# A change to a kernel

A Trainium2 kernel in raw Bass. Each change is traced through the code before it is run; then its result is given, and at the end why.

## The inputs

The reference program's inputs, by name, type and shape:

~~~text
L0_attn_input_tensor: float32 [8, 512, 256]
L0_attn_ln_gamma: float32 [256]
L0_attn_ln_beta: float32 [256]
L0_attn_W_in: float32 [256, 1160]
L0_attn_b_in: float32 [1160]
L0_attn_A_log: float32 [8]
L0_attn_D_skip: float32 [8]
L0_attn_dt_bias: float32 [8]
L0_attn_W_out: float32 [512, 256]
L0_attn_b_out: float32 [256]
L0_ffn_Wq: float32 [256, 256]
L0_ffn_bq: float32 [256]
L0_ffn_Wk: float32 [256, 256]
L0_ffn_bk: float32 [256]
L0_ffn_Wv: float32 [256, 256]
L0_ffn_bv: float32 [256]
L0_ffn_Wo: float32 [256, 256]
L0_ffn_bo: float32 [256]
L0_ffn_router_w: float32 [256, 1]
L0_ffn_router_b: float32 [1]
L0_ffn_W1: float32 [4, 256, 1024]
L0_ffn_b1: float32 [4, 1024]
L0_ffn_W2: float32 [4, 1024, 256]
L0_ffn_b2: float32 [4, 256]
L0_ffn_ln1_g: float32 [256]
L0_ffn_ln1_b: float32 [256]
L0_ffn_ln2_g: float32 [256]
L0_ffn_ln2_b: float32 [256]
~~~

## The kernel

This version passes the check below. Parts that the changes do not touch are left out, as marked.

~~~python
import concourse.bass as bass
from concourse import mybir
from contextlib import ExitStack
FP32 = mybir.dt.float32
BF16 = mybir.dt.bfloat16
I32 = mybir.dt.int32
U32 = mybir.dt.uint32
ALU = mybir.AluOpType
ACT = mybir.ActivationFunctionType
AX = mybir.AxisListType
P = 128
B, T, D = 8, 512, 256
NT = T // P
TILES = B * NT
KD = D // P
H, HD = 16, 16
UH = P // HD
PARTS = 3
PAIRS_Q = (0, 0, 1, 1, 0, 2)
PAIRS_K = (0, 1, 0, 1, 2, 0)
KS = len(PAIRS_Q) * HD
KM = KS + PARTS
# ... lines 23 to 26 left out
E, FF = 4, 1024
ETILES = TILES + E - 1
TAIL = E * P
REGION = B * T + TAIL
EPS = 1e-5
def wait(eng, sem, value):
    if not isinstance(value, int) or value > 0:
        eng.wait_ge(sem, value)
def settle(core, eng):
# ... lines 36 to 39 left out
    else:
        eng.tensor_tensor(cell, core.ones[0:1, 0:1], core.ones[0:1, 0:1], ALU.mult)
class Steps:
    def __init__(self, eng, sem, base):
        self.eng, self.sem, self.at = eng, sem, base
    def then(self, ins, core=None):
        ins.then_inc(self.sem, 1)
        self.at = self.at + 1
        self.eng.wait_ge(self.sem, self.at)
        if core:
            settle(core, core.nc.vector)
class Core:
    def __init__(self, nc, ctx, ins, out):
        self.nc, self.ctx, self.i, self.out = nc, ctx, ins, out
        self.psum = ctx.enter_context(nc.psum_tensor("psum", [P, 8, 512], FP32))
        self.bank = [self.psum[:, n] for n in range(8)]
# ... lines 56 to 60 left out
        self.rows_dram = dram("max_rows", [2, PARTS, UH * NT, P], BF16)
# ... lines 62 to 72 left out
        self.e_num = self.sb("e_num", [P, E])
        self.e_row = self.sb("e_row", [P, E])
        self.seen = self.sb("seen", [P, NT + 1, E])
# ... lines 76 to 79 left out
    def sb(self, name, shape, dt=FP32, ctx=None):
        return (ctx or self.ctx).enter_context(self.nc.sbuf_tensor(name, shape, dt))
    def sem(self, name, ctx=None):
        return (ctx or self.ctx).enter_context(self.nc.semaphore(name))
def row(vector):
    return vector.unsqueeze(0).to_broadcast([P, vector.shape[0]])
def constants(core):
    nc, c = core.nc, core
    with ExitStack() as ctx:
# ... lines 89 to 93 left out
        def _(dve):
            nc.vector.memset(c.seen[:], 0.0)
            dve.wait_ge(numbered, 1)
            nc.vector.tensor_copy(c.e_num[:], c.e_i[:]).then_inc(made, 1)
            dve.wait_ge(made, 1)
            nc.vector.tensor_scalar(c.e_row[:], c.e_num[:], float(REGION), None, ALU.mult)
# ... lines 100 to 114 left out
def project(core):
    nc, c, d = core.nc, core, core.i
    with ExitStack() as ctx:
        sb = lambda name, shape, dt=FP32: core.sb(name, shape, dt, ctx)
# ... lines 119 to 132 left out
        stats = sb("stats", [P, 2, NT, 6])
        mv = sb("mv", [P, 2, NT, 2])
        ve = sb("ve", [P, 2, NT])
        rstd = sb("rstd", [P, 2, NT])
# ... lines 137 to 158 left out
        dve_step = sem("dve_step")
# ... lines 160 to 166 left out
        def _(sp):
# ... lines 168 to 177 left out
            def batch(b, i, p):
                sp.wait_ge(xn_ready, b + 1)
                sp.dma_start(xn_tiles[b], xn[:, p]).then_inc(xn_out[p], 16)
                if not isinstance(b, int) or b + 2 < B:
                    sp.dma_start(x[:, p], x_tiles[b + 2]).then_inc(x_in[p], 16)
                sp.wait_ge(tn_taken, 2 * b + 2)
                sp.dma_start(c.nxT_dram[:, :, bass.ts(b, T)].rearrange("k p t -> p k t"),
# ... lines 185 to 205 left out
        def _(dve):
# ... lines 207 to 209 left out
            for k in range(KD):
                ins = nc.vector.tensor_scalar(wdt[:, k], wdt[:, k], g_ln[:, k:k + 1], None, ALU.mult)
            ins.then_inc(w_in, 16)
            def batch(b, i, p):
                step = Steps(dve, dve_step, STEPS * b)
                dve.wait_ge(x_in[p], 16 * (i + 1))
                for half, (src, dst) in enumerate(((x, xn), (xn, nx))):
                    for t in range(NT):
                        ins = nc.vector.bn_stats(stats[:, half, t], src[:, p, t])
                    step.then(ins, core)
                    for t in range(NT):
                        ins = nc.vector.bn_aggr(mv[:, half, t], stats[:, half, t])
                    step.then(ins)
                    nc.vector.tensor_scalar(ve[:, half], mv[:, half, :, 1], EPS, None, ALU.add).then_inc(ln_var, 1)
                    dve.wait_ge(ln_rstd, 2 * b + half + 1)
                    if half == 0:
# ... lines 226 to 228 left out
                    for t in range(NT):
                        ins = nc.vector.tensor_scalar(dst[:, p, t], src[:, p, t], mv[:, half, t, 0:1],
                                                      rstd[:, half, t:t + 1], ALU.subtract, ALU.mult)
                    step.then(ins)
                    nc.vector.tensor_copy(ve[:, half, 0:1], ve[:, half, 0:1]).then_inc(xn_ready if half == 0 else nx_ready, 1)
            def rests(b):
                for j in range(4):
# ... lines 236 to 239 left out
                    nc.vector.tensor_tensor(rest[:, j], full[:, j], parts[:, j, 0], ALU.subtract).then_inc(rest_ready, 1)
                    dve.wait_ge(rest_ready, 8 * b + 2 * j + 2)
                    nc.vector.tensor_copy(parts[:, j, 1], rest[:, j]).then_inc(mid_ready, 1)
                for half in range(2):
                    dve.wait_ge(v_ready, 2 * b + half + 1)
                    if half == 0:
                        wait(dve, v_out, 16 * b)
                    nc.vector.tensor_tensor(
                        v[:, 2 * half:2 * half + 2, :, 0:HD],
                        c.bank[6 + half][:].rearrange("p (t h e) -> p t h e", t=2, h=H),
                        bv[:].rearrange("p (h e) -> p h e", h=H).unsqueeze(1).to_broadcast([P, 2, H, HD]),
# ... lines 251 to 261 left out
        def _(pool):
            def powers(b):
                for half in range(2):
                    pool.wait_ge(ln_var, 2 * b + half + 1)
                    nc.gpsimd.tensor_tensor(rstd[:, half], ve[:, half], c.neg_half[:, 0:NT], ALU.pow).then_inc(ln_rstd, 1)
            def lows(b):
                for j in range(4):
                    pool.wait_ge(mid_ready, 4 * b + j + 1)
                    nc.gpsimd.tensor_tensor(parts[:, j, 2], rest[:, j], parts[:, j, 1], ALU.subtract).then_inc(low_ready, 1)
# ... lines 271 to 276 left out
        def _(pe):
            pe.wait_ge(w_in, WEIGHTS)
            def batch(b, p):
                for n, src in enumerate((xn, nx)):
                    pe.wait_ge((xn_ready, nx_ready)[n], b + 1)
                    for k in range(KD):
# ... lines 283 to 286 left out
                        for t in range(NT):
                            ins = nc.tensor.transpose(c.bank[k][:, bass.ts(t, P)], src[:, p, t, bass.ts(k, P)], c.ident[:])
                        ins.then_inc(t_ready, 1)
                pe.wait_ge(t_taken, 2 * b + 2)
                for j in range(4):
                    w = (wq, wk)[j % 2]
                    wait(pe, full_ready, 4 * b - 3 + j)
                    for k in range(KD):
                        ins = nc.tensor.matmul(c.bank[2 + j][:], w[:, k, bass.ts(j // 2, P)], xnT[:, k],
                                               start=k == 0, stop=k == KD - 1)
                    ins.then_inc(qk_ready, 1)
                for half in range(2):
                    wait(pe, v_taken, 2 * b - 1 + half)
                    for t in (2 * half, 2 * half + 1):
                        for k in range(KD):
                            ins = nc.tensor.matmul(c.bank[6 + half][:, bass.ts(t % 2, D)], xnT[:, k, bass.ts(t, P)],
# ... lines 303 to 305 left out
                for t in range(NT):
                    for k in range(KD):
                        ins = nc.tensor.matmul(c.bank[0][:, bass.ts(t, HEADS)], nxT[:, p, k, bass.ts(t, P)],
# ... lines 309 to 316 left out
        def _(act):
            act.wait_ge(w_in, WEIGHTS)
            def batch(b, i, p):
                for n in range(2):
                    for k in range(KD):
                        act.wait_ge(t_ready, 4 * b + 2 * n + k + 1)
                        if n == 0:
                            if k == 0:
                                wait(act, v_ready, 2 * b)
                            nc.scalar.copy(xnT[:, k], c.bank[k][:]).then_inc(t_taken, 1)
                        else:
                            if k == 0:
                                wait(act, nxT_out[p], 16 * i)
                                wait(act, dt_ready, b - 1)
                            nc.scalar.copy(nxT[:, p, k], c.bank[k][:]).then_inc(tn_taken, 1)
                for j in range(4):
                    act.wait_ge(qk_ready, 4 * b + j + 1)
                    wait(act, rest_ready, 8 * b - 6 + 2 * j)
                    nc.scalar.activation(full[:, j], c.bank[2 + j][:], ACT.Identity,
                                         bias=(bq, bk)[j % 2][:, j // 2:j // 2 + 1]).then_inc(full_ready, 1)
                act.wait_ge(dt_ready, b + 1)
                nc.scalar.copy(c.dt_all[:, bass.ts(b, NT)], c.bank[0][:, 0:NT * HEADS].rearrange("p (t h) -> p t h", t=NT)).then_inc(dt_taken, 1)
            batch(0, 0, 0)
            with act.Fori(0, B // 2 - 1) as i:
# ... lines 341 to 348 stand in the diff
    def __init__(self, b, first=False, last=False, tail=False):
        kept = [(s, j) for s, js in JOBS.items() for j in js
                if not (first and j[-1] == "-") and not (last and j[-1] == "+") and not (tail and j[-1] != "-")]
        start = 1 if first else JOBS_B * (b - 1) + 6
        if tail:
            start = JOBS_B * (B - 1) + 5
        self.of = {s: [(j, start + n) for n, (s2, j) in enumerate(kept) if s2 == s] for s in range(STEPS_B)}
def attend(core):
    nc, c, d = core.nc, core, core.i
    with ExitStack() as ctx:
        sb = lambda name, shape, dt=FP32: core.sb(name, shape, dt, ctx)
        sem = lambda name: core.sem(name, ctx)
        qs = sb("q_stack", [P, 4, UH, T], BF16)
        ks = sb("k_stack", [P, 4, UH, T], BF16)
        v = sb("v_tiles", [P, 2, NT, H * 2 * HD])
        probs = sb("probs", [P, 2, 4, T])
        nmax = sb("nmax", [P, 2, UH * NT])
        nrow = sb("nrow", [UH * NT, P])
        nrest = sb("nrest", [UH * NT, P])
        nparts = sb("nparts", [UH * NT, PARTS, P], BF16)
# ... lines 369 to 373 left out
        bo, g1, b1, rw = (sb(n, [P, D]) for n in ("bo", "g1", "b1", "rw"))
        rb = sb("rb", [P, 1])
        xnb = sb("xnb", [P, 2, NT, D])
        res = sb("res", [P, NT, D])
        norm = sb("norm", [P, NT, D])
        x1 = sb("x1", [P, NT, D])
        stats = sb("stats1", [P, NT, 6])
        mv = sb("mv1", [P, NT, 2])
        ve = sb("ve1", [P, NT])
        rstd = sb("rstd1", [P, NT])
        kt = sb("kt", [P, NT])
        keys, fl, above, pos = (sb(n, [P, NT]) for n in ("keys", "fl", "above", "pos"))
        whole = sb("whole", [P, NT], I32)
        hot = sb("hot", [P, NT, E])
        at = sb("at", [P, NT, E])
        idx = sb("idx", [P, NT], U32)
        junk = sb("junk", [1, 2])
        product = sb("product", [P, NT, D])
        w_in = sem("w_in1")
        set_up = sem("set_up")
        stack_in = [sem(f"stack_in{n}") for n in range(4)]
        v_in = [sem(f"v_in{n}") for n in range(2)]
        xn_in = [sem(f"xn_in{n}") for n in range(2)]
        rows_in = [sem(f"rows_in{n}") for n in range(2)]
        s1_ready = sem("s1_ready")
        max_done = sem("max_done")
        s2_ready = sem("s2_ready")
        exp_done = sem("exp_done")
        pv_done = sem("pv_done")
        oT_ready = sem("oT_ready")
        job_ready = sem("job_ready")
        job_taken = sem("job_taken")
        group_done = sem("group_done")
        aT_ready = sem("aT_ready")
# ... lines 408 to 413 left out
        ve_ready = sem("ve_ready")
# ... lines 415 to 417 left out
        hot_ready = sem("hot_ready")
# ... lines 419 to 422 left out
        dve_step = sem("dve_step1")
# ... lines 424 to 428 left out
        def _(sp):
            def stack(b, hf, p):
                for dst, pairs, n in ((qs, PAIRS_Q, 0), (ks, PAIRS_K, 1)):
                    for r, part in enumerate(pairs):
                        sp.dma_start(dst[HD * r:HD * r + HD, 2 * p + hf],
                                     c.parts_dram[n, b, hf, part].rearrange("(h e) t -> e h t", e=HD)
                                     ).then_inc(stack_in[2 * p + hf], 16)
# ... lines 436 to 442 left out
            sp.dma_start(rw[:], row(d["L0_ffn_router_w"].rearrange("d o -> (d o)"))).then_inc(w_in, 16)
            with nc.allow_non_contiguous_dma(reason="one number"):
                sp.dma_start(rb[:], row(d["L0_ffn_router_b"])).then_inc(w_in, 16)
            stack(0, 1, 0)
            rest(0, 0)
            def body(b, p):
                wait(sp, s2_ready, 32 * b - 16)
                stack(b + 1, 0, 1 - p)
                wait(sp, s2_ready, 32 * b)
                stack(b + 1, 1, 1 - p)
                wait(sp, res_done, 2 * b)
                rest(b + 1, 1 - p)
            body(0, 0)
            with sp.Fori(0, (B - 2) // 2) as i:
                body(2 * i + 1, 1)
                body(2 * i + 2, 0)
# ... lines 459 to 483 stand in the diff
                if s == 0:
                    pe.wait_ge(v_in[p], 16 * (q + 1))
                if k == 0:
                    wait(pe, oT_ready, 4 * b + s // 4)
                for j in range(4):
                    ins = nc.tensor.matmul(c.bank[6][32 * j:32 * j + 32], v[:, p, k, bass.ts(s // 4 * 4 + j, 32)],
                                           probs[:, s % 2, j], start=k == 0, stop=k == 3)
                ins.then_inc(pv_done, 1)
            def job(name, n, b):
                wait(pe, job_taken, n)
                if name[:2] == "OT":
                    g = 4 * b + int(name[2]) - (4 if name[-1] == "-" else 0)
                    pe.wait_ge(oT_ready, g + 1)
                    for t in range(NT):
                        ins = nc.tensor.transpose(c.bank[7][:, bass.ts(t, P)], oT[:, int(name[2]) % 2, bass.ts(t, P)], c.ident[:])
                elif name[:2] == "aT":
                    k = int(name[2])
                    pe.wait_ge(group_done, 4 * b)
                    for t in range(NT):
                        ins = nc.tensor.transpose(c.bank[7][:, bass.ts(t, P)], attn[:, t, bass.ts(k, P)], c.ident[:])
                elif name[:2] == "Wo":
                    half = int(name[2])
                    pe.wait_ge(aT_ready, 2 * b)
                    for t in (2 * half, 2 * half + 1):
                        for k in range(KD):
                            ins = nc.tensor.matmul(c.bank[7][:, bass.ts(t % 2, D)], aT[:, k, bass.ts(t, P)], wo[:, k],
                                                   start=k == 0, stop=k == KD - 1)
                elif name == "cnt-":
                    pe.wait_ge(hot_ready, b)
                    rows = c.bank[7][:, 0:NT * E]
                    nc.tensor.matmul(rows, c.upper[:], hot[:].rearrange("p t e -> p (t e)"), start=True, stop=False)
                    ins = nc.tensor.matmul(rows, c.ones[:], c.seen[:, 0:NT].rearrange("p t e -> p (t e)"), start=False, stop=True)
                else:
                    hf = int(name[3])
                    u = 2 * b + 1 if hf else 2 * b + 2
                    pe.wait_ge(max_done, UH * NT * (u + 1))
                    ins = nc.tensor.transpose(c.bank[7][0:UH * NT, 0:P], nmax[:, hf], c.ident[:])
                ins.then_inc(job_ready, 1)
# ... lines 522 to 542 stand in the diff
            with pe.Fori(0, (B - 2) // 2) as i:
                body(2 * i + 1, 1, i)
                body(2 * i + 2, 0, i + 1)
            body(B - 1, 1, B // 2 - 1, last=True)
            pv(B - 1, 1, B // 2 - 1, STEPS_B - 1)
            jobs = Jobs(B, tail=True)
            for s in range(STEPS_B):
                for name, n in jobs.of[s]:
                    job(name, n, B)
        @block.scalar
        def _(act):
            def job(name, n, b):
                if name[:2] in ("OT", "Wo", "cn"):
                    return
                act.wait_ge(job_ready, n + 1)
                if name[:2] == "aT":
                    nc.scalar.copy(aT[:, int(name[2])], c.bank[7][:]).then_inc(job_taken, 1)
                    act.wait_ge(job_taken, n + 1)
                    nc.scalar.copy(junk[0:1, 0:1], junk[0:1, 0:1]).then_inc(aT_ready, 1)
                else:
                    u = 2 * b + 1 if name[3] == "1" else 2 * b + 2
                    wait(act, rows_made, u)
                    nc.scalar.copy(nrow[:], c.bank[7][0:UH * NT, 0:P]).then_inc(job_taken, 1)
            def out_copy(g, half):
                act.wait_ge(pv_done, 4 * (g + 1))
                wait(act, group_done, g - 1)
                nc.scalar.copy(oT[:, half], c.bank[6][:]).then_inc(oT_ready, 1)
            act.wait_ge(set_up, 2)
            job("neg0+", 0, -1)
            def body(b, first=False, last=False):
                jobs = Jobs(b, first, last)
                for s in range(STEPS_B):
                    wait(act, pv_done, 16 * b + s - 1)
                    for pair in range(2):
                        act.wait_ge(s2_ready, 2 * (16 * b + s) + pair + 1)
                        nc.scalar.activation(probs[:, s % 2, 2 * pair:2 * pair + 2], c.psum[:, 2 + 2 * pair:4 + 2 * pair],
                                             ACT.Exp, scale=SCALE).then_inc(exp_done, 1)
                    if s % 4 == 0 and not (first and s == 0):
                        out_copy(4 * b + s // 4 - 1, (s // 4 - 1) % 2)
                    for name, n in jobs.of[s]:
                        job(name, n, b)
            body(0, first=True)
            with act.Fori(0, (B - 2) // 2) as i:
                body(2 * i + 1)
                body(2 * i + 2)
            body(B - 1, last=True)
            out_copy(4 * B - 1, 1)
            jobs = Jobs(B, tail=True)
            for s in range(STEPS_B):
                for name, n in jobs.of[s]:
                    job(name, n, B)
        @block.vector
# ... lines 595 to 603 stand in the diff
            def group(name, n, b):
                g = int(name[2])
                dve.wait_ge(job_ready, n + 1)
                o = c.bank[7].rearrange("p (t j e) -> p t j e", t=NT, j=4)
                nc.vector.reciprocal(rsum[:], o[:, :, :, HD]).then_inc(recip_done, 1)
                dve.wait_ge(recip_done, 4 * b + g + 1 - (4 if name[-1] == "-" else 0))
                nc.vector.tensor_tensor(
                    attn[:, :, bass.ts(g, 4 * HD)].rearrange("p t (j e) -> p t j e", j=4),
                    o[:, :, :, 0:HD], rsum[:].unsqueeze(3).to_broadcast([P, NT, 4, HD]), ALU.mult).then_inc(job_taken, 1)
                dve.wait_ge(job_taken, n + 1)
                nc.vector.tensor_copy(junk[0:1, 0:1], junk[0:1, 0:1]).then_inc(group_done, 1)
            def job(name, n, b, p):
                if name[:2] == "OT":
                    group(name, n, b)
                elif name[:2] == "Wo":
                    half = int(name[2])
                    dve.wait_ge(job_ready, n + 1)
                    dve.wait_ge(xnb_ready, b)
                    nc.vector.tensor_tensor(res[:, 2 * half:2 * half + 2], c.bank[7].rearrange("p (t e) -> p t e", t=2),
                                            xnb[:, 1 - p, 2 * half:2 * half + 2], ALU.add).then_inc(job_taken, 1)
                    dve.wait_ge(job_taken, n + 1)
                    nc.vector.tensor_copy(junk[0:1, 0:1], junk[0:1, 0:1]).then_inc(res_done, 1)
                elif name == "cnt-":
                    step = Steps(dve, dve_step, CHAIN * b - 4)
                    dve.wait_ge(job_ready, n + 1)
                    nc.vector.tensor_tensor(at[:], c.bank[7][:, 0:NT * E].rearrange("p (t e) -> p t e", t=NT),
                                            c.e_row[:].unsqueeze(1).to_broadcast([P, NT, E]), ALU.add).then_inc(job_taken, 1)
                    dve.wait_ge(job_taken, n + 1)
                    step.then(nc.vector.tensor_tensor(at[:], at[:], hot[:], ALU.mult))
                    step.then(nc.vector.tensor_reduce(pos[:], at[:], axis=AX.X, op=ALU.add))
# ... lines 634 to 693 stand in the diff
                body(2 * i + 2, 0)
            body(B - 1, 1, last=True)
# ... lines 696 to 710 stand in the diff
                    ord_ = 4
                pool.wait_ge(job_taken, ord_ + 1)
                wait(pool, rows_in[hf], 16 * b)
                step.then(nc.gpsimd.tensor_tensor(nparts[:, 0], nrow[:], c.ones[0:UH * NT], ALU.mult))
                step.then(nc.gpsimd.tensor_tensor(nrest[:], nrow[:], nparts[:, 0], ALU.subtract))
                step.then(nc.gpsimd.tensor_tensor(nparts[:, 1], nrest[:], c.ones[0:UH * NT], ALU.mult))
                nc.gpsimd.tensor_tensor(nparts[:, 2], nrest[:], nparts[:, 1], ALU.subtract).then_inc(rows_made, 1)
                pool.wait_ge(rows_made, u + 1)
                settle(core, nc.gpsimd)
                pool.dma_start(c.rows_dram[hf].rearrange("a r q -> r a q"), nparts[:]).then_inc(rows_out, 16)
                pool.wait_ge(rows_out, 16 * (u + 1))
                settle(core, nc.gpsimd)
                pool.dma_start(qs[KS:KM, 2 * p + hf].rearrange("a h t -> a (h t)"),
                               c.rows_dram[hf].rearrange("a r q -> a (r q)")).then_inc(rows_in[hf], 16)
            def add_bias(b, p, q):
                pool.wait_ge(xn_in[p], 16 * (q + 1))
                nc.gpsimd.tensor_tensor(xnb[:, p], xnb[:, p], bo[:].unsqueeze(1).to_broadcast([P, NT, D]),
                                        ALU.add).then_inc(xnb_ready, 1)
            def finish(b):
                pool.wait_ge(ve_ready, b + 1)
                nc.gpsimd.tensor_tensor(rstd[:], ve[:], c.neg_half[:, 0:NT], ALU.pow).then_inc(rstd_ready, 1)
                pool.wait_ge(norm_ready, b + 1)
                wait(pool, scattered, 16 * NT * b)
                nc.gpsimd.tensor_tensor(x1[:], norm[:], g1[:].unsqueeze(1).to_broadcast([P, NT, D]), ALU.mult).then_inc(x1_ready, 1)
                pool.wait_ge(x1_ready, 2 * b + 1)
                nc.gpsimd.tensor_tensor(x1[:], x1[:], b1[:].unsqueeze(1).to_broadcast([P, NT, D]), ALU.add).then_inc(x1_ready, 1)
            def scatter(b):
# ... lines 738 to 740 left out
                nc.gpsimd.tensor_copy(idx[:], c.pos_i[:, bass.ts(b, NT)]).then_inc(idx_done, 1)
# ... lines 742 to 744 left out
                for t in range(NT):
                    pool.indirect_dma_start(c.xg_dram, bass.IndirectOffsetOnAxis(ap=idx[:, t:t + 1], axis=0),
                                            x1[:, t], None).then_inc(scattered, 16)
            rows(0, 0, 0, 0)
            def body(b, p, q, first=False, last=False):
                rows(2 * b + 1, b, 1, p)
                add_bias(b, p, q)
                if not first:
                    finish(b - 1)
                if not last:
                    rows(2 * b + 2, b + 1, 0, 1 - p)
                if not first:
                    scatter(b - 1)
            body(0, 0, 0, first=True)
# ... lines 759 to 761 left out
            body(B - 1, 1, B // 2 - 1, last=True)
            finish(B - 1)
            scatter(B - 1)
            pool.wait_ge(scattered, 16 * NT * B)
def tables(core):
    nc, c = core.nc, core
    with ExitStack() as ctx:
        sb = lambda name, shape, dt=FP32: core.sb(name, shape, dt, ctx)
# ... lines 770 to 779 left out
        first = sb("first", [P, ETILES])
        past = sb("past", [P, E, ETILES])
        which = sb("which", [P, ETILES])
# ... lines 783 to 796 left out
        def _(pe):
            nc.tensor.matmul(c.bank[0][:, 0:E], c.ones[:], c.seen[:, NT], start=True, stop=True).then_inc(counted, 1)
# ... lines 799 to 807 left out
        def _(dve):
            v = nc.vector
            step = Steps(dve, step_sem, 0)
# ... lines 811 to 816 left out
            step.then(v.tensor_scalar(caps_i[:], caps_i[:], -P, None, ALU.bitwise_and))
            step.then(v.tensor_copy(caps[:], caps_i[:]))
            step.then(v.tensor_scalar(skip[:], caps[:], -1.0, float(REGION), ALU.mult, ALU.add))
# ... lines 820 to 823 left out
            step.then(v.tensor_copy(first[:], first_i[:]))
            for e in range(1, E):
                ins = v.tensor_scalar(past[:, e], first[:], start[:, e:e + 1], None, ALU.is_ge)
# ... lines 827 to 829 left out
            for e in range(1, E):
                step.then(v.tensor_scalar(past[:, e], past[:, e], skip[:, e - 1:e], None, ALU.mult))
                step.then(v.tensor_tensor(first[:], first[:], past[:, e], ALU.add))
            step.then(v.tensor_copy(c.row_i[:], first[:]))
            step.then(v.tensor_copy(pos[:], c.pos_i[:]))
            for e in range(1, E):
                ins = v.tensor_scalar(beyond[:, e], pos[:], float(e * REGION), skip[:, e - 1:e], ALU.is_ge, ALU.mult)
            step.then(ins)
            for e in range(1, E):
                step.then(v.tensor_tensor(pos[:], pos[:], beyond[:, e], ALU.subtract))
            step.then(v.tensor_copy(c.pos_y[:], pos[:]))
def experts(core):
    nc, c, d = core.nc, core, core.i
    with ExitStack() as ctx:
        sb = lambda name, shape, dt=FP32: core.sb(name, shape, dt, ctx)
# ... lines 845 to 855 left out
        res = sb("res_e", [P, D])
        sum_ = sb("sum_e", [P, D])
        stats, mv = sb("stats_e", [P, 6]), sb("mv_e", [P, 2])
        ve, rstd = sb("ve_e", [P, 1]), sb("rstd_e", [P, 1])
        norm = sb("norm_e", [P, 2, D])
# ... lines 861 to 867 left out
        dve_step = sem("step_e")
# ... lines 869 to 882 left out
        def _(sp):
# ... lines 884 to 896 left out
            def body(i, n, j):
                more = not isinstance(i, int) or i + 3 < ETILES
                if more:
                    r_in = first_row(i + 3)
                    wait(sp, dve_step, 4 * i - 3)
# ... lines 902 to 908 left out
        def _(pe):
            def x_transposed(i, n, j):
                pe.wait_ge(xg_in[n], 16 * (j + 1))
                wait(pe, x_tk, i)
                for k in range(KD):
                    ins = nc.tensor.transpose(c.bank[0][:, bass.ts(k, P)], xg[:, n, bass.ts(k, P)], c.ident[:])
                ins.then_inc(x_t, 1)
            def up(i, n):
# ... lines 917 to 919 left out
                for m in range(NH):
                    for k in range(KD):
                        ins = nc.tensor.matmul(c.bank[1 + m], xgT[:, n % 2, k], w1[:, bass.ds(e, 1), k, bass.ts(m, 512)],
                                               start=k == 0, stop=k == KD - 1)
                    ins.then_inc(h_mm, 1)
            def h_transposed(i):
                for m in range(2):
                    pe.wait_ge(h_sb, 2 * i + 1 + m)
                    wait(pe, h_tk, 2 * i - 1 + m)
                    for k in range(4):
                        ins = nc.tensor.transpose(c.bank[3 + m][:, bass.ts(k, P)], h[:, bass.ts(4 * m + k, P)], c.ident[:])
# ... lines 931 to 942 left out
            def body(i, n, j):
                h_transposed(i)
                if not isinstance(i, int) or i + 1 < ETILES:
                    up(i + 1, n + 1)
                if not isinstance(i, int) or i + 2 < ETILES:
# ... lines 948 to 951 left out
        def _(act):
            act.wait_ge(w_in, 16 * 18)
            def x_copy(i, n):
                act.wait_ge(x_t, i + 1)
                wait(act, h_mm, 2 * i - 2)
                nc.scalar.copy(xgT[:, n % 2], c.bank[0][:, 0:KD * P].rearrange("p (k q) -> p k q", k=KD)).then_inc(x_tk, 1)
            x_copy(0, 0)
            def body(i, n, j):
                if not isinstance(i, int) or i + 1 < ETILES:
# ... lines 961 to 968 left out
        def _(dve):
            dve.wait_ge(w_in, 16 * 18)
            def bias(i):
                e = dve.value_load(c.which_i[0:1, bass.ds(i, 1)], min_val=0, max_val=E - 1)
                for m in range(NH):
                    dve.wait_ge(h_mm, 2 * i + 1 + m)
                    wait(dve, h_t, 2 * i - 1 + m)
                    nc.vector.tensor_tensor(h[:, bass.ts(m, 512)].unsqueeze(1), c.bank[1 + m].unsqueeze(1),
                                            b1[:, bass.ds(e, 1), bass.ts(m, 512)], ALU.add).then_inc(h_sb, 1)
            def tail(i, n):
                e = dve.value_load(c.which_i[0:1, bass.ds(i, 1)], min_val=0, max_val=E - 1)
                step = Steps(dve, dve_step, 4 * i)
                dve.wait_ge(y_mm, i + 1)
                nc.vector.tensor_tensor(sum_[:].unsqueeze(1), c.bank[5][:, 0:D].unsqueeze(1), b2[:, bass.ds(e, 1)],
                                        ALU.add).then_inc(y_tk, 1)
                dve.wait_ge(y_tk, i + 1)
                step.then(nc.vector.tensor_tensor(res[:], sum_[:], xg[:, n], ALU.add))
                step.then(nc.vector.bn_stats(stats[:], res[:]), core)
                step.then(nc.vector.bn_aggr(mv[:], stats[:]))
                nc.vector.tensor_scalar(ve[:], mv[:, 1:2], EPS, None, ALU.add).then_inc(ve_r, 1)
                dve.wait_ge(rstd_r, i + 1)
                wait(dve, y_r, 2 * i - 2)
                step.then(nc.vector.tensor_scalar(norm[:, n % 2], res[:], mv[:, 0:1], rstd[:], ALU.subtract, ALU.mult))
            bias(0)
            def body(i, n, j):
                if not isinstance(i, int) or i + 1 < ETILES:
# ... lines 995 to 998 left out
        def _(pool):
            pool.wait_ge(w_in, 16 * 18)
            def body(i, n, j):
                pool.wait_ge(ve_r, i + 1)
                nc.gpsimd.tensor_tensor(rstd[:], ve[:], c.neg_half[:, 0:1], ALU.pow).then_inc(rstd_r, 1)
                pool.wait_ge(dve_step, 4 * i + 4)
                wait(pool, y_out[n % 2], 16 * (2 * j + n // 2))
                nc.gpsimd.tensor_tensor(y[:, n % 2], norm[:, n % 2], g2[:], ALU.mult).then_inc(y_r, 1)
# ... lines 1007 to 1009 left out
def mamba(core):
    nc, c, d = core.nc, core, core.i
    with ExitStack() as ctx:
        sb = lambda name, shape, dt=FP32: core.sb(name, shape, dt, ctx)
# ... lines 1014 to 1084 left out
        def _(sp):
# ... lines 1086 to 1088 left out
            with nc.allow_non_contiguous_dma(reason="small vectors"):
# ... lines 1090 to 1093 left out
                for half in range(2):
                    ld(bC_in[STATE * half:STATE * half + STATE], b_in[C0:C0 + STATE].rearrange("(p o) -> p o", o=1))
            for k in range(2):
                ld(wc2[:, :, bass.ts(k, STATE)], d["L0_attn_W_in"][:, C0:C0 + STATE].rearrange("(k p) n -> p k n", p=P))
# ... lines 1098 to 1105 left out
            def load(i, n):
                sp.dma_start(nxT[:, n], c.nxT_dram[:, :, bass.ts(i, P)].rearrange("k p t -> p k t")).then_inc(nx_in[n], 16)
# ... lines 1108 to 1111 left out
            def body(i, b, n):
                sp.wait_ge(r_r, i + 1)
                sp.dma_start(r_t[i], r[:, n % 2]).then_inc(r_out[n % 2], 16)
                if not isinstance(i, int) or i + NT < TILES:
# ... lines 1116 to 1122 left out
        def _(pe):
# ... lines 1124 to 1132 left out
            for j in range(JI):
                for k in range(KD):
                    mm(c.bank[2][:, j:j + 1], win[:, k, bass.ts(j, P)], be_ln[:, k:k + 1], start=k == 0, stop=k == 1)
# ... lines 1136 to 1220 left out
        def _(act):
# ... lines 1222 to 1228 left out
            def front(i, n):
# ... lines 1230 to 1236 left out
                nc.scalar.activation(th[:], z[:], ACT.Tanh, scale=0.5).then_inc(th_r, 1)
# ... lines 1238 to 1247 left out
            def body(i, b, n):
# ... lines 1249 to 1252 left out
                if n < NT - 1:
                    act.wait_ge(h_r, 3 * b + n + 1)
                    act.wait_ge(y_mm, i + 1)
                    for odd in range(2):
                        rows = slice(STATE * odd, STATE * odd + STATE)
                        nc.scalar.copy(HB[rows, :, bass.ts(odd, PW)], Hs[rows]).then_inc(HB_r, 1)
            chunks(act, body)
        @block.vector
        def _(dve):
# ... lines 1262 to 1264 left out
            v.tensor_copy(be_wide[:], be_ln[:].unsqueeze(2).to_broadcast([P, KD, P])).then_inc(set_step, 1)
# ... lines 1266 to 1294 left out
            v.tensor_tensor(a_all[:], c.dt_all[:], a_row[:].unsqueeze(1).to_broadcast([P, TILES, HEADS]),
                            ALU.mult).then_inc(set_done, 1)
            H0 = step.at
            def front_a(i, n):
# ... lines 1299 to 1310 left out
                v.tensor_tensor(dtx[:, p], xs[:].rearrange("p (h e) -> p h e", h=HEADS),
                                c.dt_all[:, bass.ds(i, 1)].rearrange("p o h -> p (o h)").unsqueeze(2).to_broadcast([P, HEADS, PW]),
                                ALU.mult).then_inc(dtx_r, 1)
            def front_b(i, n):
                p = n % 2
                dve.wait_ge(g_mm, i + 1)
                v.tensor_tensor(Gm[:], c.bank[1][:, 3 * P:4 * P], c.upper[:], ALU.mult).then_inc(Gm_r, 1)
                dve.wait_ge(Gm_r, i + 1)
                dve.wait_ge(L_r, i + 1)
                v.tensor_tensor(M[:, p], L[:, p], Gm[:].unsqueeze(1).to_broadcast([P, HEADS, P]), ALU.mult).then_inc(M_r, 1)
                dve.wait_ge(E_r, i + 1)
                v.tensor_tensor(CE[:, p], E2[:, p], CT[:, p].unsqueeze(1).to_broadcast([P, JI, P]), ALU.mult).then_inc(CE_r, 1)
                dve.wait_ge(th_r, i + 1)
                v.scalar_tensor_tensor(out=gate[:, p], in0=th[:], scalar=1.0, in1=z[:], op0=ALU.add,
                                       op1=ALU.mult).then_inc(gate_r, 1)
# ... lines 1326 to 1328 left out
            def body(i, b, n):
# ... lines 1330 to 1337 left out
                v.tensor_tensor(yg[:], c.bank[7].rearrange("p (j t) -> p j t", t=P), gate[:, n % 2], ALU.mult).then_inc(yg_r, 1)
                if n < NT - 1:
# ... lines 1340 to 1344 left out
                    else:
                        v.tensor_tensor(Hs[:], Hs[:], E2[:, n % 2, :, P - 1:P].to_broadcast([P, JI, PW]),
                                        ALU.mult).then_inc(h_step, 1)
# ... lines 1348 to 1357 left out
        def _(pool):
            pool.wait_ge(set_done, 1)
            g = nc.gpsimd
            def front(i, b, n):
# ... lines 1362 to 1370 left out
                g.tensor_tensor(aU[:, p], c.upper[:].unsqueeze(1).to_broadcast([P, HEADS, P]),
                                a_all[:, bass.ds(i, 1)].rearrange("p o h -> p (o h)").unsqueeze(2).to_broadcast([P, HEADS, P]),
                                ALU.mult).then_inc(aU_r, 1)
                pool.wait_ge(xs_r, i + 1)
                wait(pool, y_mm, i - 1)
                g.tensor_tensor(xsD[:, p], xs[:].rearrange("p (h e) -> p h e", h=HEADS),
                                d_row[:].unsqueeze(2).to_broadcast([P, HEADS, PW]), ALU.mult).then_inc(xsD_r, 1)
                pool.wait_ge(dtx_r, i + 1)
                pool.wait_ge(L_r, i + 1)
                g.tensor_tensor(wdtx[:, p], dtx[:, p], L[:, p, :, P - 1:P].to_broadcast([P, HEADS, PW]), ALU.mult).then_inc(wdtx_r, 1)
# ... lines 1381 to 1395 left out
        core = Core(nc, ctx, ins, out)
# ... lines 1397 to 1412 left out
    arrays, ins = {}, {}
# ... lines 1414 to 1416 left out
        ins[name] = nc.dram_tensor("in_" + name, a.shape, mybir.dt.from_np(a.dtype), kind="ExternalInput").ap()
# ... lines 1418 to 1421 left out
~~~

## The check

Each version is built for the chip and then run in the instruction-level simulator with its race detector on. The run must end, and the outputs must be finite and agree with the reference within bounds. A version can fail by a data race, a semaphore race, a deadlock, NaN or inf, wrong values, a read of memory that it has not written, or a refusal by the build. The simulator fills memory that was never written with NaN and refuses most reads of bytes that still belong to an earlier tile.

## Change 1, to the kernel above

~~~diff
--- before.py
+++ after.py
@@ -341,8 +341,9 @@
                 batch(2 * i + 1, i, 1)
                 batch(2 * i + 2, i + 1, 0)
             batch(B - 1, B // 2 - 1, 1)
-JOBS = {1: ["OT3-"], 3: ["aT0-"], 4: ["aT1-", "neg1"], 5: ["OT0"], 7: ["Wo0-"], 8: ["Wo1-"], 9: ["OT1"],
-        12: ["neg0+"], 13: ["OT2"], 15: ["cnt-"]}
+JOBS = {1: ["OT3-"], 2: ["aT0-"], 3: ["neg1"], 4: ["aT1-"], 5: ["OT0"], 6: ["Wo0-"], 7: ["Wo1-"], 9: ["OT1"],
+        11: ["neg0+"], 13: ["OT2"], 15: ["cnt-"]}
+AHEAD = 5
 JOBS_B = sum(len(j) for j in JOBS.values())
 STEPS_B = 16
 class Jobs:
@@ -459,25 +460,24 @@
         @block.tensor
         def _(pe):
             pe.wait_ge(w_in, 6 * 16)
-            def s1(b, hf, p, q, head):
+            def s1(b, hf, p, q, head, tiles=range(NT)):
                 n = (2 * b + hf) * UH * NT + head * NT
-                if head == 0:
+                if head == 0 and 0 in tiles:
                     pe.wait_ge(stack_in[2 * p + hf], LOADS * (q + 1))
-                for t in range(NT):
+                for t in tiles:
                     wait(pe, max_done, n + t - 1)
                     nc.tensor.matmul(c.bank[t % 2], qs[0:KS, 2 * p + hf, head, bass.ts(t, P)],
                                      ks[0:KS, 2 * p + hf, head], start=True, stop=True).then_inc(s1_ready, 1)
-            def s2(b, p, s):
+            def s2(b, p, s, pair):
                 hf, g, k = s // 8, s // 4 % 2, s % 4
-                if s % 8 == 0:
+                if s % 8 == 0 and pair == 0:
                     pe.wait_ge(rows_in[hf], 16 * (b + 1))
                     pe.wait_ge(set_up, 2)
-                for pair in range(2):
-                    wait(pe, exp_done, 2 * (16 * b + s) + pair - 1)
-                    for j in (2 * pair, 2 * pair + 1):
-                        ins = nc.tensor.matmul(c.bank[2 + j], ks[0:KM, 2 * p + hf, 4 * g + j, bass.ts(k, P)],
-                                               qs[0:KM, 2 * p + hf, 4 * g + j], start=True, stop=True)
-                    ins.then_inc(s2_ready, 1)
+                wait(pe, exp_done, 2 * (16 * b + s) + pair - 1)
+                for j in (2 * pair, 2 * pair + 1):
+                    ins = nc.tensor.matmul(c.bank[2 + j], ks[0:KM, 2 * p + hf, 4 * g + j, bass.ts(k, P)],
+                                           qs[0:KM, 2 * p + hf, 4 * g + j], start=True, stop=True)
+                ins.then_inc(s2_ready, 1)
             def pv(b, p, q, s):
                 k = s % 4
                 pe.wait_ge(exp_done, 2 * (16 * b + s) + 2)
@@ -522,21 +522,28 @@
             for head in range(UH):
                 s1(0, 0, 0, 0, head)
             job("neg0+", 0, -1)
-            for head in range(4):
+            for head in range(AHEAD):
                 s1(0, 1, 0, 0, head)
             def body(b, p, q, first=False, last=False):
                 jobs = Jobs(b, first, last)
                 for s in range(STEPS_B):
-                    s2(b, p, s)
-                    if s < 4:
-                        s1(b, 1, p, q, 4 + s)
+                    w = AHEAD + s - UH
+                    if w < 0:
+                        ahead = lambda t: s1(b, 1, p, q, AHEAD + s, (t,))
                     elif not last:
-                        w = s - 4
-                        s1(b + 1, w // UH, 1 - p, q + p, w % UH)
+                        ahead = lambda t: s1(b + 1, w // UH, 1 - p, q + p, w % UH, (t,))
+                    else:
+                        ahead = lambda t: None
+                    ahead(0)
+                    s2(b, p, s, 0)
+                    ahead(1)
+                    s2(b, p, s, 1)
+                    ahead(2)
                     if s == 0 and not first:
                         pv(b - 1, 1 - p, q - (1 - p), STEPS_B - 1)
                     elif s > 0:
                         pv(b, p, q, s - 1)
+                    ahead(3)
                     for name, n in jobs.of[s]:
                         job(name, n, b)
             body(0, 0, 0, first=True)
@@ -595,9 +602,9 @@
         def _(dve):
             nc.vector.memset(junk[:], 0.0).then_inc(set_up, 1)
             dve.wait_ge(w_in, 6 * 16)
-            def maxima(b, hf, head):
+            def maxima(b, hf, head, tiles=range(NT)):
                 n = (2 * b + hf) * UH * NT + head * NT
-                for t in range(NT):
+                for t in tiles:
                     dve.wait_ge(s1_ready, n + t + 1)
                     nc.vector.tensor_reduce(nmax[:, hf, head * NT + t:head * NT + t + 1], c.bank[t % 2], axis=AX.X,
                                             op=ALU.max, negate=True).then_inc(max_done, 1)
@@ -634,60 +641,78 @@
                     step.then(nc.vector.tensor_scalar(pos[:], pos[:], -1.0, None, ALU.add))
                     nc.vector.tensor_copy(c.pos_i[:, bass.ds(NT * b - NT, NT)], pos[:]).then_inc(pos_ready, 1)
                     step.then(nc.vector.tensor_copy(c.seen[:, 0], c.seen[:, NT]))
-            def finish(b, s):
-                step = Steps(dve, dve_step, CHAIN * b)
-                if s == 9:
+            def finish(b, s, half):
+                v = nc.vector
+                if (s, half) == (8, 1):
                     dve.wait_ge(res_done, 2 * b + 2)
                     for t in range(NT):
-                        ins = nc.vector.bn_stats(stats[:, t], res[:, t])
-                    step.then(ins, core)
+                        ins = v.bn_stats(stats[:, t], res[:, t])
+                    Steps(dve, dve_step, CHAIN * b).then(ins, core)
+                if (s, half) == (9, 0):
                     for t in range(NT):
-                        ins = nc.vector.bn_aggr(mv[:, t], stats[:, t])
-                    step.then(ins)
-                    nc.vector.tensor_scalar(ve[:], mv[:, :, 1], EPS, None, ALU.add).then_inc(ve_ready, 1)
-                if s == 10:
+                        ins = v.bn_aggr(mv[:, t], stats[:, t])
+                    Steps(dve, dve_step, CHAIN * b + 1).then(ins)
+                    v.tensor_scalar(ve[:], mv[:, :, 1], EPS, None, ALU.add).then_inc(ve_ready, 1)
+                if (s, half) == (10, 0):
                     dve.wait_ge(rstd_ready, b + 1)
                     wait(dve, x1_ready, 2 * b)
                     for t in range(NT):
-                        ins = nc.vector.tensor_scalar(norm[:, t], res[:, t], mv[:, t, 0:1], rstd[:, t:t + 1],
-                                                      ALU.subtract, ALU.mult)
+                        ins = v.tensor_scalar(norm[:, t], res[:, t], mv[:, t, 0:1], rstd[:, t:t + 1], ALU.subtract, ALU.mult)
                     ins.then_inc(norm_ready, 1)
-                if s == 12:
+                if (s, half) == (12, 1):
                     dve.wait_ge(x1_ready, 2 * b + 2)
                     for t in range(NT):
-                        ins = nc.vector.tensor_tensor_reduce(out=product[:, t], in0=x1[:, t], in1=rw[:], scale=1.0, scalar=0.0,
-                                                             op0=ALU.mult, op1=ALU.add, accum_out=kt[:, t:t + 1])
-                    step.at = CHAIN * b + 2
-                    step.then(ins)
-                    step.then(nc.vector.tensor_scalar(keys[:], kt[:], rb[:], None, ALU.add))
-                    step.then(nc.vector.tensor_copy(whole[:], keys[:]))
-                    step.then(nc.vector.tensor_copy(fl[:], whole[:]))
-                    step.then(nc.vector.tensor_tensor(above[:], fl[:], keys[:], ALU.is_gt))
-                    step.then(nc.vector.tensor_tensor(fl[:], fl[:], above[:], ALU.subtract))
-                    step.then(nc.vector.tensor_copy(whole[:], fl[:]))
-                    step.then(nc.vector.tensor_scalar(whole[:], whole[:], E - 1, None, ALU.bitwise_and))
-                    step.then(nc.vector.tensor_copy(fl[:], whole[:]))
-                    step.then(nc.vector.tensor_tensor(hot[:], fl[:].unsqueeze(2).to_broadcast([P, NT, E]),
-                                                      c.e_num[:].unsqueeze(1).to_broadcast([P, NT, E]), ALU.is_equal))
-                    for t in range(NT):
-                        step.then(nc.vector.tensor_tensor(c.seen[:, t + 1], c.seen[:, t], hot[:, t], ALU.add))
-                    nc.vector.tensor_copy(junk[0:1, 0:1], junk[0:1, 0:1]).then_inc(hot_ready, 1)
+                        ins = v.tensor_tensor_reduce(out=product[:, t], in0=x1[:, t], in1=rw[:], scale=1.0, scalar=0.0,
+                                                     op0=ALU.mult, op1=ALU.add, accum_out=kt[:, t:t + 1])
+                    ins.then_inc(dve_step, 1)
+                if (s, half) == (13, 0):
+                    dve.wait_ge(dve_step, CHAIN * b + 3)
+                    step = Steps(dve, dve_step, CHAIN * b + 3)
+                    step.then(v.tensor_scalar(keys[:], kt[:], rb[:], None, ALU.add))
+                    step.then(v.tensor_copy(whole[:], keys[:]))
+                    v.tensor_copy(fl[:], whole[:]).then_inc(dve_step, 1)
+                if (s, half) == (13, 1):
+                    dve.wait_ge(dve_step, CHAIN * b + 6)
+                    step = Steps(dve, dve_step, CHAIN * b + 6)
+                    step.then(v.tensor_tensor(above[:], fl[:], keys[:], ALU.is_gt))
+                    step.then(v.tensor_tensor(fl[:], fl[:], above[:], ALU.subtract))
+                    v.tensor_copy(whole[:], fl[:]).then_inc(dve_step, 1)
+                if (s, half) == (14, 0):
+                    dve.wait_ge(dve_step, CHAIN * b + 9)
+                    step = Steps(dve, dve_step, CHAIN * b + 9)
+                    step.then(v.tensor_scalar(whole[:], whole[:], E - 1, None, ALU.bitwise_and))
+                    v.tensor_copy(fl[:], whole[:]).then_inc(dve_step, 1)
+                if (s, half) == (14, 1):
+                    dve.wait_ge(dve_step, CHAIN * b + 11)
+                    step = Steps(dve, dve_step, CHAIN * b + 11)
+                    step.then(v.tensor_tensor(hot[:], fl[:].unsqueeze(2).to_broadcast([P, NT, E]),
+                                              c.e_num[:].unsqueeze(1).to_broadcast([P, NT, E]), ALU.is_equal))
+                    v.tensor_tensor(c.seen[:, 1], c.seen[:, 0], hot[:, 0], ALU.add).then_inc(dve_step, 1)
+                if (s, half) == (15, 0):
+                    dve.wait_ge(dve_step, CHAIN * b + 13)
+                    step = Steps(dve, dve_step, CHAIN * b + 13)
+                    for t in range(1, NT):
+                        step.then(v.tensor_tensor(c.seen[:, t + 1], c.seen[:, t], hot[:, t], ALU.add))
+                    v.tensor_copy(junk[0:1, 0:1], junk[0:1, 0:1]).then_inc(hot_ready, 1)
             CHAIN = 2 + 10 + NT + 4
             for head in range(UH):
                 maxima(0, 0, head)
-            for head in range(4):
+            for head in range(AHEAD):
                 maxima(0, 1, head)
             def body(b, p, first=False, last=False):
                 jobs = Jobs(b, first, last)
                 for s in range(STEPS_B):
-                    if s < 4:
-                        maxima(b, 1, 4 + s)
-                    elif not last:
-                        maxima(b + 1, (s - 4) // UH, (s - 4) % UH)
-                    for name, n in jobs.of[s]:
-                        job(name, n, b, p)
-                    if not first:
-                        finish(b - 1, s)
+                    w = AHEAD + s - UH
+                    for half in range(2):
+                        tiles = (2 * half, 2 * half + 1)
+                        if w < 0:
+                            maxima(b, 1, AHEAD + s, tiles)
+                        elif not last:
+                            maxima(b + 1, w // UH, w % UH, tiles)
+                        for name, n in jobs.of[s - 1] if half == 0 and s > 0 else jobs.of[s] if half and s == STEPS_B - 1 else ():
+                            job(name, n, b, p)
+                        if not first:
+                            finish(b - 1, s, half)
             body(0, 0, first=True)
             with dve.Fori(0, (B - 2) // 2) as i:
                 body(2 * i + 1, 1)
@@ -696,15 +721,19 @@
             jobs = Jobs(B, tail=True)
             for s in range(STEPS_B):
                 for name, n in jobs.of[s]:
-                    job(name, n, B, 0)
-                finish(B - 1, s)
+                    if name != "cnt-":
+                        job(name, n, B, 0)
+                for half in range(2):
+                    finish(B - 1, s, half)
+            (name, n), = jobs.of[STEPS_B - 1]
+            job(name, n, B, 0)
         @block.gpsimd
         def _(pool):
             nc.gpsimd.memset(ks[KS:KM], 1.0).then_inc(set_up, 1)
             pool.wait_ge(w_in, 6 * 16)
             def rows(u, b, hf, p):
                 step = Steps(pool, pool_step, 3 * u)
-                ord_ = 0 if isinstance(b, int) and b == 0 and hf == 0 else JOBS_B * (b - 1) + 6 + (3 if hf else 8 - JOBS_B)
+                ord_ = 0 if isinstance(b, int) and b == 0 and hf == 0 else JOBS_B * (b - 1) + 6 + (2 if hf else 8 - JOBS_B)
                 if isinstance(b, int) and b == 0 and hf == 1:
                     ord_ = 1
                 if isinstance(b, int) and b == 1 and hf == 0:
~~~

### Trace

1. Hunks in order.
 - JOBS moves: aT0- to step 2, neg1 to 3, aT1- to 4 (now after neg1), Wo0-/Wo1- to 6/7, neg0+ to 11. AHEAD = 5.
 - PE: `s1` takes tiles (banks 0, 1); `s2` takes one pair (banks 2-5).
 - PE body interleaves s1 tiles with s2 and pv.
 - DVE `maxima` takes tiles. `finish` is cut into (step, half) pieces with `dve_step` values written out.
 - DVE body runs the jobs of step s-1 at half 0 of step s.
 - The tail defers cnt-.
 - Pool `rows`: offset 3 becomes 2.

2. Job numbers. The order is now OT3-, aT0-, neg1, aT1-, OT0, Wo0-, Wo1-, OT1, neg0+, OT2, cnt-: 11 jobs.
 - b=0 keeps neg1=1, OT0=2, OT1=3, neg0+=4, OT2=5.
 - b=1 starts at 6, so neg1 is 6+2=8, as `(2 if hf else ...)` says. neg0+ is at offset 8, and `8 - JOBS_B` applied with b+1 gives the same number.
 - The last body (b=7) starts at 72 and holds 10 jobs; the tail starts at 11*7+5=82. The numbers agree.

3. s1 ahead. Heads 0-4 of (b,1) come before body b, heads 5-7 at steps 0-2. Then w=0..12 covers (b+1,0) heads 0-7 at steps 3-10 and (b+1,1) heads 0-4 at steps 11-15.
 - neg1 at step 3 waits `max_done` 32(2b+2), which DVE reaches at step 2. neg0+ at step 11 follows step 10.
 - Is nmax overwritten early? Half 1 is rewritten from step 11. The rewrite waits on s1_ready from a matmul issued after the neg1 transpose, and the Trainium skill says MATMULs start and complete in program order. That closes it.
 - Bank t%2 reuse needs n+t-1 maxima, which is what the wait asks.

4. s2 and exp: pair 0 of step s waits 2(16b+s)-1, pair 1 waits 2(16b+s); these are the exps of the same pair one step earlier. Banks 2-5 are protected.

5. Could PE and DVE block each other? At step 2 PE issues tiles 0-3, then waits `group_done` 4b. DVE takes tiles 0, 1, then OT3- from step 1, then tiles 2, 3. PE's tile 3 needs tiles 0, 1 reduced, which precede OT3-. At step 15 PE's cnt- waits hot_ready, raised by finish (15,0), before DVE's own cnt- job at half 1. Progress is possible at each.

6. finish counts. Increments are 1 (stats), 2 (aggr), 3 (reduce), 6, 9, 11, 13, then 14-16. cnt- starts from `CHAIN * b - 4`, which is 20(b-1)+16, and adds 4 to reach 20b. Each piece's opening wait (3, 6, 9, 11, 13) matches the last increment of the piece before. Wo1- runs on DVE at (8,0), before stats at (8,1). In the tail the deferred cnt- follows finish (15,0).

7. What did the moved neg1 separate? ACT's aT job does `nc.scalar.copy(aT...)` with job_taken, waits job_taken, then `nc.scalar.copy(junk[0:1, 0:1], junk[0:1, 0:1]).then_inc(aT_ready, 1)`. DVE's `group` ends with `nc.vector.tensor_copy(junk[0:1, 0:1], junk[0:1, 0:1]).then_inc(group_done, 1)`. Both read and write the same 4 bytes of junk.
 Before the change, neg1 lay between aT1- and OT0. OT0 on PE therefore waited for the job_taken of ACT's nrow copy, which follows the junk copy in ACT's FIFO. Now OT0 follows aT1- directly, and its `wait(pe, job_taken, n)` is met by the aT copy itself, before the junk copy.

8. Does another wait order the two? Take a middle body, say b=3. PE runs OT0 at step 5, and DVE takes it at (6,0) after maxima tiles 0, 1 of step 6. Tile 1 is issued by `ahead(1)` after `s2(b, p, 6, 0)`, which waited exp_done 2(16b+6)-1, that is exp (5, pair 0). ACT issues that exp after the step 4 junk copy. So middle bodies are ordered through tile 1.

9. The last body, b=7: from step 3 `ahead = lambda t: None`, and DVE runs no maxima (`elif not last`). aT1- is job 75, OT0 is 76.
 - ACT step 4: exps, out_copy(28), aT1 copy raising job_taken to 76, wait 76, junk copy.
 - PE step 5: s2(5,·) waits exp_done up to 2(16*7+5)=234, the step 4 exps; pv waits the same 234 and, with k=0, oT_ready 28, raised earlier. OT0 waits job_taken 76 and oT_ready 29. out_copy(28) precedes the aT1 job on ACT. None of these waits covers the junk copy.
 - DVE (6,0): job_ready 77, reciprocal, recip_done, multiply, job_taken 77, junk copy. These come from PE and DVE. No wait on aT_ready or on a later exp appears, and finish has no piece before (8,1).
 So ACT's junk copy and DVE's junk copy both descend from job_taken 76 by separate paths, and nothing orders them.

10. Could the PE's aT_ready wait help? It sits in Wo0-, `pe.wait_ge(aT_ready, 2 * b)`, now step 6, after OT0. Too late for OT0's group. In the tail, aT1- is followed by Wo0-, which does wait aT_ready, so it is ordered there. Body 0 has no aT job. Only body 7 exposes the pair.

11. The other direction, DVE's junk before ACT's: aT0- waits group_done 4b from OT3-, which follows all earlier DVE junk writes. Ordered.

12. Remaining data. attn is rewritten by OT0 after its job_ready, hence after the aT1 transposes. hot and seen are rewritten after cnt-'s job_ready. x1 is protected by norm_ready and scattered. No added operand changes engine or memory kind.

13. Weighing. Counts, banks and progress hold. The one fault is the junk cell in the last body, where two engines read and write the same bytes. The value copied is harmless zero, so no wrong number would follow, but the race detector looks at order. In time the DVE copy probably lands well after ACT's, so the forecast depends on the detector judging order by semaphores rather than by overlap. The expected failure is a data race on junk between the scalar and vector engines at b=7.

Verdict before the run: it fails with a data race (chance of passing: 17 in 100).

### Result

The version failed with a data race.

~~~text
RaceCondition: Single-core race (core 0)
READ(junk) without proper synchronization with prior op WRITE(junk) which is Activation instruction #379, but this READ is only synchronized with Activation instructions through #378.
Prior Instruction I-4322 : ACT TensorCopy wait:S[job_taken]>=76 out=[dt.float32@junk_set:[[2, 1], [1, 1]]] in=[dt.float32@junk_set:[[2, 1], [1, 1]]]  update:S[aT_ready]++1
Current Instruction I-5587 : DVE TensorCopy wait:S[job_taken]>=77 out=[dt.float32@junk_set:[[2, 1], [1, 1]]] in=[dt.float32@junk_set:[[2, 1], [1, 1]]]  update:S[group_done]++1
~~~

## Trying a fix

Step 9 found this fault. I-4322 is ACT's `aT_ready` junk copy after `job_taken` 76; I-5587 is DVE's `group_done` copy after `job_taken` 77, synchronized only through Activation #378. A junk cell private to ACT removes the conflict without another wait.

~~~diff
--- before.py
+++ after.py
@@ -389,5 +389,5 @@
         at = sb("at", [P, NT, E])
         idx = sb("idx", [P, NT], U32)
-        junk = sb("junk", [1, 2])
+        junk = sb("junk", [1, 3])
         product = sb("product", [P, NT, D])
         w_in = sem("w_in1")
@@ -566,5 +566,5 @@
                     nc.scalar.copy(aT[:, int(name[2])], c.bank[7][:]).then_inc(job_taken, 1)
                     act.wait_ge(job_taken, n + 1)
-                    nc.scalar.copy(junk[0:1, 0:1], junk[0:1, 0:1]).then_inc(aT_ready, 1)
+                    nc.scalar.copy(junk[0:1, 2:3], junk[0:1, 2:3]).then_inc(aT_ready, 1)
                 else:
                     u = 2 * b + 1 if name[3] == "1" else 2 * b + 2
~~~

ACT and DVE copies now touch disjoint bytes. The DVE memset fills `junk[:]`, the new cell included, and ACT waits `set_up` 2 before its jobs. No semaphore count or job order changes. The tensor grows by four bytes, a small space risk. A later fault in the tail may have been hidden, but its recounted waits agree, so a pass is likely. Chance of passing: 87 in 100.

The patched version passed the check.

The run confirms that the build, the race detector and the values pass with ACT on its own cell; the patched version was not run on a chip. The patch cures the fault: the two engines' copies share no bytes, and no wait is added. It gives up four bytes and none of the new job order. A `wait(pe, aT_ready, 2 * b)` in OT0's job would also order the copies; no run tried it.

## Why change 1 failed

A wait covers only what its increment follows: the aT copy's increment comes before ACT's junk copy. In the passing kernel neg1 stood between aT1- and OT0, so OT0 waited for ACT's later nrow copy.

By the code, a chip's numbers would be unharmed: after the memset to zero, every printed use of junk copies a zero onto itself, and no printed line computes with it. The patch therefore removes an unordered access, not a wrong number.

The trace in hindsight. The forecast was right. Step 9 decided it, with step 7 naming the lost neg1 and step 8 clearing the middle bodies. One number in step 9 is false: "with k=0, oT_ready 28, raised earlier". For s=4, `wait(pe, oT_ready, 4 * b + s // 4)` gives 28+1=29, the same value OT0 awaits. That count is raised by out_copy(28), which ACT issues before the aT1 job, so the finding stands. The result settles the doubt in step 13: the detector judges order by synchronization. The guess there that the DVE copy "probably lands well after ACT's" was not measured. The patched version's pass agrees that the shared cell was the fault.

To carry over. When jobs in a cross-engine chain are reordered, list which waits the moved job used to carry for its neighbours, and check scratch cells that two engines share for signalling, especially in the last trip where other work that gave order is dropped.
